# A change to a kernel

A Trainium2 kernel in raw Bass. Each change is traced through the code before it is run; then its result is given, and at the end why.

## The inputs

The reference program's inputs, by name, type and shape:

~~~text
x: float32 [3125, 32]
src: int32 [100000]
dst: int32 [100000]
edge_attr_3: float32 [100000, 3]
L0_gnn_w: float32 [4, 32, 32]
L0_gnn_fc_w: float32 [1, 64]
L0_gnn_fc_b: float32 [1]
L0_gnn_bias: float32 [32]
L1_gnn_Wq: float32 [32, 32]
L1_gnn_Wk: float32 [32, 32]
L1_gnn_Wv: float32 [32, 32]
L1_gnn_Wo: float32 [32, 32]
L2_gnn_W1: float32 [64, 32, 32]
L2_gnn_R1: float32 [32, 32]
L2_gnn_b1: float32 [32]
L2_gnn_g1: float32 [32]
L2_gnn_be1: float32 [32]
L2_gnn_W2: float32 [64, 32, 32]
L2_gnn_R2: float32 [32, 32]
L2_gnn_b2: float32 [32]
L2_gnn_g2: float32 [32]
L2_gnn_be2: float32 [32]
L2_gnn_W3: float32 [64, 32, 32]
L2_gnn_R3: float32 [32, 32]
L2_gnn_b3: float32 [32]
L2_gnn_g3: float32 [32]
L2_gnn_be3: float32 [32]
L3_gnn_Wq: float32 [4, 32, 32]
L3_gnn_Wk: float32 [4, 32, 32]
L3_gnn_Wv: float32 [4, 32, 32]
L3_gnn_Wout: float32 [32, 32]
~~~

## The kernel

This version passes the check below. Parts that the changes do not touch are left out, as marked.

~~~python
import concourse.bass as bass
from concourse import mybir
from contextlib import ExitStack
FP = mybir.dt.float32
BF = mybir.dt.bfloat16
I32 = mybir.dt.int32
U8 = mybir.dt.uint8
ALU = mybir.AluOpType
ACT = mybir.ActivationFunctionType
AX = mybir.AxisListType
P = 128
NODES = 3125
EDGES = 100000
F = 32
H = 4
NT = (NODES + P - 1) // P
# ... lines 17 to 21 left out
R = 8
MAXBLOCKS = (EDGES + R * NODES) // R
G = (MAXBLOCKS + P - 1) // P
NB = G * P
# ... lines 26 to 30 left out
class Chain:
    def __init__(self, eng, sem):
        self.eng, self.sem, self.n = eng, sem, 0
    def __call__(self, ins):
        ins.then_inc(self.sem, 1)
        self.n += 1
        self.eng.wait_ge(self.sem, self.n)
    def add(self, ins):
        ins.then_inc(self.sem, 1)
        self.n += 1
    def sync(self):
        self.eng.wait_ge(self.sem, self.n)
def build(nc, A, out, D, upto=99):
    ctx = ExitStack()
    with ctx:
        def sb(name, shape, dt=FP):
            return ctx.enter_context(nc.sbuf_tensor(name, shape, dt))
        def sem(name):
            return ctx.enter_context(nc.semaphore(name))
        bank = [ctx.enter_context(nc.psum_tensor(f"bank{i}", [P, 512], FP)) for i in range(8)]
        ident = sb("ident", [P, P])
        identb = sb("identb", [P, P], BF)
        iota_i = sb("iota_i", [P, P], I32)
        iota_b = sb("iota_b", [P, P], BF)
        below = sb("below", [P, P])
        above = sb("above", [P, P])
# ... lines 57 to 60 left out
        def carve(n, dt=FP, parts=P):
            k = n if dt in (FP, I32) else (n + 1) // 2
# ... lines 63 to 65 left out
        key_i = [carve(ET, I32, EP) for _ in range(2)]
# ... lines 67 to 70 left out
        tmp_i = carve(ET, I32, EP)
# ... lines 72 to 74 left out
        def carve2(n, dt=FP, parts=P):
            k = n if dt in (FP, I32) else (n + 1) // 2
# ... lines 77 to 90 left out
        pos_st = [sb(f"pos_st{u}", [EP, 2, EB], I32) for u in range(2)]
# ... lines 92 to 95 left out
        nblk_i = sb("nblk_i", [P, NT], I32)
        start = [sb(f"start{k}", [P, NT]) for k in range(2)]
        start_i = [sb(f"start_i{k}", [P, NT], I32) for k in range(2)]
        last_i = [sb(f"last_i{k}", [P, NT], I32) for k in range(2)]
        tot = sb("tot", [P, NT])
        zero = sb("zero", [P, 512])
# ... lines 102 to 104 left out
        s_load = sem("s_load"); s_const = sem("s_const"); s_pool = sem("s_pool")
        s_dve = sem("s_dve"); s_gate = sem("s_gate")
        s_fill = sem("s_fill"); s_filled = sem("s_filled"); s_keys = sem("s_keys")
        s_oh = sem("s_oh"); s_hist = sem("s_hist"); s_histall = sem("s_histall")
        s_nblk = sem("s_nblk"); s_prefix = sem("s_prefix"); s_start = sem("s_start")
        s_base0 = sem("s_base0"); s_flag = sem("s_flag")
        s_oh2 = sem("s_oh2"); s_T = sem("s_T"); s_ohT = sem("s_ohT"); s_key = sem("s_key")
        s_cp = [sem(f"s_cp{k}") for k in range(2)]; s_acc = [sem(f"s_acc{k}") for k in range(2)]
        s_look = sem("s_look"); s_rank = sem("s_rank"); s_pick = sem("s_pick"); s_bl = sem("s_bl"); s_pay = sem("s_pay")
        s_pos = sem("s_pos"); s_sc = [sem(f"s_sc{u}") for u in range(2)]
# ... lines 115 to 123 left out
        comb = sb("comb", [P, G * 32])
        fill0 = comb[:, 0:1024]
        lnm = sb("lnm", [P, NT])
# ... lines 127 to 145 stand in the diff
        w3 = sb("w3", [F, 3, H * F]); w3T = sb("w3T", [F, 3, H * F]); wout = sb("wout", [F, F])
        wqk = sb("wqk", [F, H * F]); wvo = sb("wvo", [F, H * F]); wvocat = sb("wvocat", [P, F])
        cw = sb("cw", [P, 16, F]); cr = sb("cr", [F, 3, F]); cb = sb("cb", [F, 9])
        sel = sb("sel", [H, 2, P]); sel_i = sb("sel_i", [H, 2, P], I32)
        mask = sb("mask", [P, P // R, 16]); mask_i = comb[:, 1024:1024 + 2 * P].bitcast(I32).rearrange("p (b k) -> p b k", b=P // R)
        prt_i = sb("prt_i", [P, 1], I32); prt_f = sb("prt_f", [P, 1])
# ... lines 152 to 167 left out
        m12 = [fill_all[:, u * 2048:(u + 1) * 2048].rearrange("p (j c) -> p j c", j=R) for u in range(2)]
# ... lines 169 to 174 left out
        bn = sb("bn", [F, 8])
        NW = 26
        s_slread = sem("s_slread"); s_yn = sem("s_yn")
# ... lines 178 to 184 stand in the diff
        s_tp = sem("s_tp"); s_tc = sem("s_tc"); s_tabr = sem("s_tabr"); s_tabw = sem("s_tabw")
        s_stage = sem("s_stage"); s_rows = [[sem(f"s_rows{l}_{u}") for u in range(2)] for l in range(6)]
        s_prod = sem("s_prod"); s_raw = sem("s_raw"); s_scored = sem("s_scored"); s_bmax = sem("s_bmax"); s_dif = sem("s_dif")
        s_exp = sem("s_exp"); s_ev = sem("s_ev"); s_den = sem("s_den"); s_wv = sem("s_wv"); s_part = sem("s_part")
        s_partT = sem("s_partT"); s_penr = sem("s_penr"); s_carry = sem("s_carry"); s_runmax = sem("s_runmax")
        s_dd = sem("s_dd"); s_ww = sem("s_ww"); s_w0 = sem("s_w0"); s_wx = sem("s_wx"); s_wE = sem("s_wE")
        s_den1 = sem("s_den1"); s_denS = sem("s_denS"); s_num1 = sem("s_num1"); s_numS = sem("s_numS")
        s_back = sem("s_back"); s_outst = sem("s_outst"); s_outw = [sem(f"s_outw{u}") for u in range(2)]
        s_comb = sem("s_comb"); s_norm = sem("s_norm"); s_aT = sem("s_aT"); s_aTc = sem("s_aTc"); s_fin = sem("s_fin")
        s_xb = sem("s_xb"); s_b12 = sem("s_b12"); s_m12 = sem("s_m12"); s_tb = sem("s_tb"); s_tsb = sem("s_tsb")
        s_msg = sem("s_msg"); s_agg = sem("s_agg"); s_y = sem("s_y"); s_yc = sem("s_yc"); s_bnv = sem("s_bnv"); s_bns = sem("s_bns")
        s_xT = sem("s_xT"); s_xTp = sem("s_xTp"); s_cw = sem("s_cw"); s_cwuse = sem("s_cwuse"); s_xout = sem("s_xout"); s_done = sem("s_done")
        CH = [(c, min(4, NT - c)) for c in range(0, NT, 4)]
        NCH = len(CH)
        ATT = {0: 0, 1: 1, 5: 2}
        CONV = {2: 0, 3: 1, 4: 2}
        TABF = {0: 36, 1: 64, 2: F, 3: F, 4: F, 5: F}
# ... lines 202 to 207 stand in the diff
            body(0, 0, 0)
            with eng.Fori(0, (G - 1) // 2) as i:
                body(2 * i + 1, 1, i)
                body(2 * i + 2, 0, i + 1)
        def batches(eng, body):
            body(0, 0)
            body(1, 1)
            with eng.Fori(1, SORTS // 2) as i:
# ... lines 216 to 219 left out
        def _(sp):
            n = 0
            for k, name in enumerate(("src", "dst")):
                sp.dma_start(key_i[k], A[name].rearrange("(p t) -> p t", p=EP)).then_inc(s_load, 16)
            with nc.allow_non_contiguous_dma(reason="single columns of a few small vectors"):
                W = []
                W.append(sp.dma_start(x[:, 0:NT - 1, :], A["x"][0:(NT - 1) * P, :].rearrange("(t p) f -> p t f", p=P)))
                W.append(sp.dma_start(w0[:, :, :], A["L0_gnn_w"].rearrange("h f o -> f h o")))
                W.append(sp.dma_start(w0cat[:, :], A["L0_gnn_w"].rearrange("h f o -> (h f) o")))
                W.append(sp.dma_start(fcw[:, :, :], A["L0_gnn_fc_w"].rearrange("a (s o) -> a s o", s=2).to_broadcast([F, 2, F])))
                W.append(sp.dma_start(fcb[:, :], A["L0_gnn_fc_b"].rearrange("(a b) -> a b", b=1).to_broadcast([P, 1])))
                W.append(sp.dma_start(bias0[:, :], A["L0_gnn_bias"].rearrange("(a b) -> a b", a=1).to_broadcast([P, F])))
                for i, name in enumerate(("Wk", "Wv", "Wq")):
                    W.append(sp.dma_start(wkvq[:, i * F:(i + 1) * F], A["L1_gnn_" + name]))
                W.append(sp.dma_start(wo[:, :], A["L1_gnn_Wo"]))
                for i, name in enumerate(("Wq", "Wk", "Wv")):
                    W.append(sp.dma_start(w3[:, i, :].rearrange("f (h o) -> f h o", h=H), A["L3_gnn_" + name].rearrange("h f o -> f h o")))
                W.append(sp.dma_start(wout[:, :], A["L3_gnn_Wout"]))
                for i in range(3):
                    W.append(sp.dma_start(cr[:, i, :], A[f"L2_gnn_R{i + 1}"]))
                    for j, name in enumerate(("b", "g", "be")):
                        W.append(sp.dma_start(cb[:, 3 * i + j:3 * i + j + 1], A[f"L2_gnn_{name}{i + 1}"].rearrange("(c a) -> c a", a=1)))
# ... lines 242 to 245 left out
                sp.dma_start(x[0:LASTN, NT - 1, :], A["x"][(NT - 1) * P:NODES, :]).then_inc(s_xl, 16)
            sp.dma_start(attr, A["edge_attr_3"].rearrange("(p t) c -> p (t c)", p=EP)).then_inc(s_load, 16)
            sp.wait_ge(s_fill, 4)
            sp.dma_start(D["slots0"].rearrange("(g c) a -> g (c a)", g=G), comb[0:G, 0:1024]).then_inc(s_filled, 16)
            sp.dma_start(D["slots1"].rearrange("(g c) a -> g (c a)", g=G), fill[0:G, :, :].rearrange("p c a -> p (c a)")).then_inc(s_filled, 16)
            for k in range(2):
                sp.dma_start(D[f"flags{k}"].rearrange("(g c) a -> g (c a)", g=G), zero[0:G, 0:P]).then_inc(s_filled, 16)
# ... lines 253 to 255 left out
            def load_groups(k):
                sp.dma_start(flg[:, :], D[f"flags{k}"].rearrange("(g p) a -> g (p a)", p=P)).then_inc(s_slots, 16)
                w = 4 if k else 1
                sp.dma_start(comb[:, 0:G * R * w].rearrange("p (g c) -> p g c", g=G),
# ... lines 260 to 269 stand in the diff
                rowsrc = (tab[:, 0:NT * f].rearrange("p (t c) -> p t c", c=f) if l in (0, 1) else h[:, :, :])
                sp.dma_start(D[f"tab{l}"][0:NT * P, :].rearrange("(t p) c -> p t c", p=P), rowsrc).then_inc(s_tabw, 16)
# ... lines 272 to 278 stand in the diff
                src = out_st if l in ATT else cout
                def store(g, u, o):
# ... lines 281 to 287 stand in the diff
            for l in range(LAYERS):
                if l < 2:
                    if l:
                        sp.wait_ge(s_done, 1)
                    load_groups(l)
                if l in CONV:
# ... lines 294 to 299 stand in the diff
            sp.dma_start(out[0:(NT - 1) * P, :].rearrange("(t p) f -> p t f", p=P), x[:, 0:NT - 1, :]).then_inc(s_xout, 16)
            sp.dma_start(out[(NT - 1) * P:NODES, :], x[0:LASTN, NT - 1, :]).then_inc(s_xout, 16)
            sp.wait_ge(s_xout, 32)
        @block.gpsimd
        def _(pool):
            c = Chain(pool, s_pool)
            c.add(nc.gpsimd.memset(ident[:, :], 0.0))
            c.add(nc.gpsimd.memset(below[:, :], 1.0))
            c.add(nc.gpsimd.memset(above[:, :], 1.0))
            c.add(nc.gpsimd.memset(ones[:, :], 1.0))
            c(nc.gpsimd.iota(iota_i[:, :], pattern=[[1, P]], base=0, channel_multiplier=0))
            nc.gpsimd.affine_select(out=ident[:, :], in_=ident[:, :], compare_op=ALU.not_equal, fill=1.0, base=0,
# ... lines 312 to 314 left out
            nc.gpsimd.affine_select(out=above[:, :], in_=above[:, :], compare_op=ALU.is_gt, fill=0.0, base=0,
# ... lines 316 to 320 left out
            nc.gpsimd.iota(prt_i[:, :], pattern=[[0, 1]], base=0, channel_multiplier=1).then_inc(s_const, 1)
# ... lines 322 to 331 left out
            for k in range(2):
                for t in range(NT):
                    n = P if t < NT - 1 else LASTN
                    pool.indirect_dma_start(
                        out=D[f"flags{k}"], out_offset=bass.IndirectOffsetOnAxis(ap=start_i[k][0:n, t:t + 1], axis=0),
                        in_=ones[0:n, 0:1], in_offset=None).then_inc(s_flag, 16)
            def scatter(g, u):
                gates[0] = g
                gate((s_pos, g + 1))
                for j in range(EB):
                    pool.indirect_dma_start(
                        out=D["slots1"], out_offset=bass.IndirectOffsetOnAxis(ap=pos_st[u][:, 1, j:j + 1], axis=0),
                        in_=pay_st[u][:, j, :], in_offset=None).then_inc(s_sc[u], 16)
                    pool.indirect_dma_start(
# ... lines 346 to 369 stand in the diff
                if l == 1:
                    pool.wait_ge(s_slread, 1)
                w = PF[l] + H if l in ATT else F
                for t in range(NT):
                    pool.indirect_dma_start(
                        out=comb[:, t * w:(t + 1) * w], out_offset=None, in_=D[f"blk{l}"],
                        in_offset=bass.IndirectOffsetOnAxis(ap=last_i[0 if l == 0 else 1][:, t:t + 1], axis=0)).then_inc(s_comb, 16)
        @block.vector
        def _(dve):
# ... lines 379 to 383 left out
            v.memset(zero[:, :], 0.0).then_inc(s_fill, 1)
            dve.wait_ge(s_const, 8)
            c.add(v.tensor_copy(identb[:, :], ident[:, :]))
            c.add(v.tensor_copy(iota_b[:, :], iota_i[:, :]))
            c(v.memset(onesb[:, :], 1.0))
            v.memset(x[:, NT - 1, :], 0.0).then_inc(s_xpad, 1)
            c.add(v.memset(eps[:, :], EPS))
# ... lines 391 to 396 stand in the diff
            dve.wait_ge(s_w, 16 * NW)
            for i in range(2):
                c(v.tensor_tensor(wtmp[:, :, :], w0[:, :, :], fcw[:, i:i + 1, :].to_broadcast([F, H, F]), ALU.mult))
# ... lines 400 to 411 left out
            def onehots(g, u, done):
                for k in range(2):
                    v.tensor_tensor(ohlo[k][u], iota_b[0:EP, None, :].to_broadcast([EP, EB, P]),
                                    lo_b[k][:, bass.ds(g * EB, EB)].unsqueeze(2).to_broadcast([EP, EB, P]),
                                    ALU.is_equal).then_inc(done, 1)
                    v.tensor_tensor(ohhi[k][u], iota_b[0:EP, None, 0:NT].to_broadcast([EP, EB, NT]),
                                    hi_b[k][:, bass.ds(g * EB, EB)].unsqueeze(2).to_broadcast([EP, EB, NT]),
                                    ALU.is_equal).then_inc(done, 1)
            def count(g, u):
                if not (isinstance(g, int) and g < 2):
# ... lines 422 to 425 left out
            for k in range(2):
# ... lines 427 to 435 left out
                c(v.tensor_tensor(start[k][:, :], start[k][:, :], tot[:, :], ALU.subtract))
# ... lines 437 to 443 left out
            def columns(g, u):
                onehots(g, u, s_oh2)
                for k in range(2):
                    v.tensor_copy(lo_st[u][:, k, :], lo_b[k][:, bass.ds(g * EB, EB)]).then_inc(s_oh2, 1)
                    v.tensor_scalar(hi_st[u][:, k, :], hi_b[k][:, bass.ds(g * EB, EB)], 128.0, None, ALU.mult).then_inc(s_oh2, 1)
                    v.tensor_copy(keys_st[u][:, k, :], key_f[k][:, bass.ds(g * EB, EB)]).then_inc(s_oh2, 1)
            def positions(g, u):
                dve.wait_ge(s_key, g + 1)
                for k in range(2):
                    for j in range(EB):
                        v.scalar_tensor_tensor(junk[:, k * EB + j, :], keyrow[k][j], keys_st[u][:, k, j:j + 1],
                                               below[0:EP, 0:EP], ALU.is_equal, ALU.mult,
# ... lines 456 to 463 left out
                if not (isinstance(g, int) and g < 2):
                    dve.wait_ge(s_sc[u], (g - u) * (EB * 16))
                v.tensor_copy(pay_st[u][:, :, :], payload[:, bass.ds(g * EB, EB), :]).then_inc(s_pay, 1)
                v.tensor_copy(srt_st[u][:, :], key_f[1][:, bass.ds(g * EB, EB)]).then_inc(s_pay, 1)
# ... lines 468 to 475 left out
            with dve.Fori(1, SORTS // 2) as i:
# ... lines 477 to 487 left out
            c(v.reciprocal(rcnt[:, :], rcnt[:, :]))
            dve.wait_ge(s_xl, 16)
# ... lines 490 to 501 stand in the diff
                c(v.tensor_scalar(valid[:, :, :], slot, float(DUMMY), None, ALU.is_lt))
                c(v.tensor_scalar(pen[:, :, :], valid[:, :, :], -1.0, BIG, ALU.add, ALU.mult))
                if k:
                    for n, (j, fld) in enumerate((j, fld) for j in range(R) for fld in range(4)):
                        dve.wait_ge(s_slT, n + 1)
                        dst = idx_c[:, 0:G, j] if fld == 0 else attr_c[:, fld - 1, :, j]
                        v.tensor_copy(dst, bank[4 + n % 2][:, 0:G]).then_inc(s_slc, 1)
                    dve.wait_ge(s_slc, 32)
# ... lines 510 to 515 left out
                        for kk in range(4):
                            c(v.tensor_scalar(line, a, -1.0, 1.0 + kk, ALU.mult, ALU.add))
                            c(v.scalar_tensor_tensor(hats[:, :, d, kk], a, 1.0 - kk, line, ALU.add, ALU.min))
# ... lines 519 to 525 stand in the diff
                c(v.tensor_reduce(lnm[:, :], x[:, :, :], AX.X, ALU.add))
                c(v.tensor_scalar(lnm[:, :], lnm[:, :], 1.0 / F, None, ALU.mult))
                c(v.tensor_tensor(cx, x[:, :, :], lnm[:, :].unsqueeze(2).to_broadcast([P, NT, F]), ALU.subtract))
# ... lines 529 to 533 left out
                c(v.tensor_tensor(cx, cx, lns[:, :].unsqueeze(2).to_broadcast([P, NT, F]), ALU.mult))
# ... lines 535 to 540 left out
            def node_tables(l):
                a, f, q, w = ATT[l], TABF[l], QF[l], WAYS[l]
# ... lines 543 to 557 left out
                        v.tensor_copy(qt[:, t:t + m, F:], ps[:, :, F:]).then_inc(s_tc, 1)
                dve.wait_ge(s_tc, 2 * NCH * (a + 1))
                c.sync()
# ... lines 561 to 571 stand in the diff
                    dve.wait_ge(s_stage, l * (G + 2))
                for u in range(2):
                    stage(l, u, u)
# ... lines 575 to 582 stand in the diff
                        v.scalar_tensor_tensor(sc_[:, :, :], dif[:, :, :], 0.2, dif[:, :, :], ALU.mult, ALU.max).then_inc(s_raw, 1)
                    elif l == 1:
                        pr = prod[:, 0:R * F].rearrange("p (r c) -> p r c", c=F)
                        v.tensor_tensor(pr, X[:, :, 0:F], Q.unsqueeze(1).to_broadcast([P, R, F]), ALU.mult).then_inc(s_prod, 1)
                        dve.wait_ge(s_prod, n)
                        v.tensor_reduce(sc_[:, :, :].rearrange("p r h -> p (r h)"), prod[:, 0:R * F].rearrange("p (a c) -> p a c", c=F // H), AX.X, ALU.add).then_inc(s_raw, 1)
                    else:
                        pr = prod[:, :].rearrange("p (r h c) -> p r h c", h=H, c=F)
                        v.tensor_tensor(pr, X.unsqueeze(2).to_broadcast([P, R, H, F]),
                                        Q.rearrange("p (h c) -> p h c", h=H).unsqueeze(1).to_broadcast([P, R, H, F]), ALU.mult).then_inc(s_prod, 1)
# ... lines 593 to 595 left out
                    v.tensor_tensor(sc_[:, :, :], sc_[:, :, :], pen[:, bass.ds(g, 1), :].rearrange("p a r -> p (a r)").unsqueeze(2).to_broadcast([P, R, H]), ALU.add).then_inc(s_scored, 1)
                    dve.wait_ge(s_scored, n)
                    if not (isinstance(g, int) and g == 0 and a == 0):
# ... lines 599 to 601 left out
                    v.tensor_tensor(dif[:, :, :], sc_[:, :, :], stat[:, H:2 * H].unsqueeze(1).to_broadcast([P, R, H]), ALU.subtract).then_inc(s_dif, 1)
                def weigh(g, u):
                    n = a * G + g + 1
                    dve.wait_ge(s_exp, n)
                    v.tensor_tensor(ex[:, :, :], ex[:, :, :], valid[:, bass.ds(g, 1), :].rearrange("p a r -> p (a r)").unsqueeze(2).to_broadcast([P, R, H]), ALU.mult).then_inc(s_ev, 1)
                    dve.wait_ge(s_ev, n)
                    v.tensor_reduce(stat[:, 0:H], ex[:, :, :].rearrange("p r h -> p h r"), AX.X, ALU.add).then_inc(s_den, 1)
                def sums(g, u):
                    n = a * G + g + 1
                    X = rows[u][:, 0:R * f].rearrange("p (r c) -> p r c", c=f)
                    if l == 1:
                        pr = prod[:, 0:R * F].rearrange("p (r h c) -> p r h c", h=H, c=F // H)
                        v.tensor_tensor(pr, X[:, :, F:2 * F].rearrange("p r (h c) -> p r h c", h=H),
                                        ex[:, :, :].unsqueeze(3).to_broadcast([P, R, H, F // H]), ALU.mult).then_inc(s_wv, 1)
                        dve.wait_ge(s_wv, n)
                        v.tensor_reduce(part[:, 0:F], prod[:, 0:R * F].rearrange("p (r c) -> p c r", c=F), AX.X, ALU.add).then_inc(s_part, 1)
                    else:
                        pr = prod[:, :].rearrange("p (r h c) -> p r h c", h=H, c=F)
                        v.tensor_tensor(pr, X[:, :, 0:F].unsqueeze(2).to_broadcast([P, R, H, F]),
                                        ex[:, :, :].unsqueeze(3).to_broadcast([P, R, H, F]), ALU.mult).then_inc(s_wv, 1)
# ... lines 622 to 625 left out
                def carry_max(g):
                    n = a * G + g + 1
                    sm = same[0:H, bass.ds(g * P, P)]
# ... lines 629 to 635 left out
                    v.tensor_tensor(dd[:, 0, :], bank[1][0:H, P:2 * P], runmax[:, 1:P + 1], ALU.subtract).then_inc(s_dd, 1)
                    v.tensor_tensor(dd[:, 1, :], runmax[:, 0:P], runmax[:, 1:P + 1], ALU.subtract).then_inc(s_dd, 1)
                    dve.wait_ge(s_dd, 3 * n - 1)
                    v.tensor_scalar(dd[:, 1, :], dd[:, 1, :], 0.0, None, ALU.min).then_inc(s_dd, 1)
                def carry_den(g, u):
                    n = a * G + g + 1
                    sm = same[0:H, bass.ds(g * P, P)]
# ... lines 643 to 656 left out
                def body(g, u, o):
                    scores(g, u, o)
                    carry_max(g - 1)
                    weigh(g, u)
                    carry_den(g - 1, 1 - u)
                    sums(g, u)
                    carry_num(g - 1, 1 - u)
# ... lines 664 to 672 left out
            def attention_nodes(l):
# ... lines 674 to 680 left out
                for hh in range(H):
                    m = pf // H
                    v.tensor_tensor(cm[:, :, hh * m:(hh + 1) * m], cm[:, :, hh * m:(hh + 1) * m],
                                    cm[:, :, pf + hh:pf + hh + 1].to_broadcast([P, NT, m]), ALU.mult).then_inc(s_norm, 1)
# ... lines 685 to 689 left out
                if l == 0:
                    v.tensor_tensor(x[:, :, :], x[:, :, :], bias0[:, None, :].to_broadcast([P, NT, F]), ALU.add).then_inc(s_done, 1)
# ... lines 692 to 694 left out
            def convolution(l):
                q = CONV[l]
                dve.wait_ge(s_stage, l * (G + 2))
# ... lines 698 to 700 left out
                def body(g, u, o):
                    n = q * G + g + 1
                    X = rows[u][:, 0:R * F].rearrange("p (j c) -> p j c", c=F)
                    hat = hats[:, bass.ds(g * R, R), :, :]
                    if not (isinstance(g, int) and g < 2 and q == 0):
                        dve.wait_ge(s_tb, n - 2)
                    v.tensor_tensor(b12[:, :, :].rearrange("p j (b a) -> p j b a", b=4),
                                    hat[:, :, 2, :].unsqueeze(3).to_broadcast([P, R, 4, 4]),
                                    hat[:, :, 1, :].unsqueeze(2).to_broadcast([P, R, 4, 4]), ALU.mult).then_inc(s_b12, 1)
                    dve.wait_ge(s_b12, n)
                    v.tensor_tensor(m12[u].rearrange("p j (b k) -> p j b k", k=16), b12[:, :, :].unsqueeze(2).to_broadcast([P, R, P // R, 16]),
                                    mask[:, :, :].unsqueeze(1).to_broadcast([P, R, P // R, 16]), ALU.mult).then_inc(s_m12, 1)
                    dve.wait_ge(s_rows[l][u], (o + 1) * (R * 16))
                    v.tensor_tensor(xb[u], X.unsqueeze(2).to_broadcast([P, R, 4, F]),
                                    hat[:, :, 0, :].unsqueeze(3).to_broadcast([P, R, 4, F]), ALU.mult).then_inc(s_xb, 1)
                    dve.wait_ge(s_xb, n)
                    stage(l, g + 2, u)
                    if not (isinstance(g, int) and g < 2):
                        scan(g - 2, u)
                def scan(g, u):
                    n = q * G + g + 1
                    dve.wait_ge(s_msg, n)
# ... lines 723 to 736 left out
            def conv_nodes(l):
# ... lines 738 to 741 left out
                v.tensor_tensor(cm, cm, rcnt[:, :].unsqueeze(2).to_broadcast([P, NT, F]), ALU.mult).then_inc(s_yn, 1)
# ... lines 743 to 752 left out
                v.tensor_scalar(var, var, 1.0 / NODES, None, ALU.mult).then_inc(s_bnv, 1)
# ... lines 754 to 765 left out
            for l in range(LAYERS):
# ... lines 767 to 772 left out
                if l in ATT:
# ... lines 774 to 780 left out
        def _(pe):
            mm = nc.tensor.matmul
            pe.wait_ge(s_fill, 4)
            for k in range(2):
                mm(hist[k], zero[:, 0:P], zero[:, 0:NT], start=True, stop=False)
            def count(g, u):
                pe.wait_ge(s_oh, 4 * g + 4)
                for k in range(2):
                    for j in range(EB):
                        last = mm(hist[k], ohlo[k][u][:, j, :], ohhi[k][u][:, j, :], start=False, stop=False)
                last.then_inc(s_hist, 1)
            batches(pe, count)
            for k in range(2):
                mm(hist[k], zero[:, 0:P], zero[:, 0:NT], start=False, stop=True).then_inc(s_histall, 1)
            for k in range(2):
# ... lines 796 to 798 left out
                mm(bank[3][:, 0:NT], above[:, :], nblk[k][:, :], start=True, stop=True)
                mm(bank[3][:, NT:2 * NT], ones[:, :], nblk[k][:, :], start=True, stop=True).then_inc(s_prefix, 1)
            pe.wait_ge(s_start, 2)
            for k in range(2):
                mm(hist[k], ident[:, :], start[k][:, :], start=True, stop=True).then_inc(s_acc[k], 1)
            def rank(g, u):
                first = isinstance(g, int) and g == 0
                pe.wait_ge(s_oh2, 10 * g + 10)
                for k in range(2):
                    if k or not first:
# ... lines 809 to 812 left out
                for j in range(EB):
                    for k in range(2):
                        pe.wait_ge(s_cp[k], EB * g + j + 1)
                        mm(hist[k], ohlo[k][u][:, j, :], ohhi[k][u][:, j, :], start=False, stop=True,
                           skip_group_check=True).then_inc(s_acc[k], 1)
                if not first:
                    pe.wait_ge(s_pick, 2 * g)
                for k in range(2):
                    pe.wait_ge(s_ohT, 2 * g + k + 1)
                    for j in range(EB):
                        last = mm(look[k][:, j, :], ohloT[k][:, j, :], base_sb[k][:, j, :], start=True, stop=True)
                    last.then_inc(s_look, 1)
                if not first:
                    pe.wait_ge(s_rank, 16 * g)
                for k in range(2):
                    for j in range(EB):
                        lo = lo_st[u][:, k, j:j + 1].to_broadcast([EP, EP])
                        hi = hi_st[u][:, k, j:j + 1].to_broadcast([EP, EP])
                        mm(keyrow[k][j], lo, identb[0:EP, 0:EP], start=True, stop=False)
                        last = mm(keyrow[k][j], hi, identb[0:EP, 0:EP], start=False, stop=True)
                last.then_inc(s_key, 1)
            batches(pe, rank)
            tr = nc.tensor.transpose
            def bank_ours(i):
                mm(bank[i][0:F, 0:1], zero[:, 0:F], zero[:, 0:1], start=True, stop=True)
            pe.wait_ge(s_wT, 3)
            pe.wait_ge(s_rank, 16 * SORTS)
            for hh in range(H):
                one = slice(hh * F, (hh + 1) * F)
                mm(bank[3][0:F, hh * F:(hh + 1) * F], w3T[:, 0, one], w3T[:, 1, one], start=True, stop=True)
                last = mm(bank[3][0:F, P + hh * F:P + (hh + 1) * F], w3T[:, 2, one], wout[:, :], start=True, stop=True)
            last.then_inc(s_wp, 1)
            def prepare(k):
# ... lines 846 to 854 stand in the diff
                        if n >= 2:
                            pe.wait_ge(s_slc, n - 1)
                        view = fill_all[0:G, j * 512:(j + 1) * 512].rearrange("g (s c) -> g s c", c=4)
                        tr(bank[4 + n % 2][:, 0:G], view[:, :, fld], ident[0:G, 0:G]).then_inc(s_slT, 1)
            def h_transposed(n):
                pe.wait_ge(s_h, n + 1)
                for i, (t, m) in enumerate(CH):
                    if i >= 2:
                        pe.wait_ge(s_hTc, NCH * n + i - 1)
                    for k in range(m):
                        last = tr(bank[4 + i % 2][0:F, k * P:(k + 1) * P], h[:, t + k, :], ident[:, :])
                    last.then_inc(s_hTp, 1)
            def node_tables(l):
                a, w = ATT[l], WAYS[l]
                wt = {0: wa, 1: wkvq, 5: wqk}[l]
                pe.wait_ge(s_hTc, NCH * ((0, 1, 2, 5).index(l) + 1))
                for i, (t, m) in enumerate(CH):
                    if i >= 2:
                        pe.wait_ge(s_tc, 2 * NCH * a + 2 * (i - 1))
                    for k in range(m):
                        last = mm(bank[6 + i % 2][:, k * w:(k + 1) * w], hT[:, (t + k) * P:(t + k + 1) * P], wt[:, :], start=True, stop=True)
# ... lines 876 to 881 stand in the diff
                    pe.wait_ge(s_part, n)
                    tr(bank[0][0:pf, 0:P], part[:, 0:pf], ident[:, :])
                    tr(bank[1][0:H, 0:P], stat[:, 0:H], ident[:, :])
                    tr(bank[1][0:H, P:2 * P], stat[:, H:2 * H], ident[:, :]).then_inc(s_partT, 1)
                def outward(g, u):
                    n = a * G + g + 1
                    pe.wait_ge(s_w0, n)
                    mm(bank[2][:, 0:2 * P], sel[:, 0 if pf == P else 1, :], ww[:, :, :].rearrange("p a b -> p (a b)"),
# ... lines 890 to 892 left out
                    if not (isinstance(g, int) and g == 0):
                        pe.wait_ge(s_outst, l * G + g)
                    if pf < P:
# ... lines 896 to 910 stand in the diff
                w = pf + H
                wt = {0: w0cat, 1: wo, 5: wvocat}[l]
                cm = comb[:, 0:NT * w].rearrange("p (t c) -> p t c", c=w)
                pe.wait_ge(s_norm, 4 * (a + 1))
                pe.wait_ge(s_vod, 64)
                def products(i):
                    t, m = CH[i]
                    pe.wait_ge(s_aTc, NCH * a + i + 1)
                    for k in range(m):
                        n = t + k
                        last = mm(bank[6 + n // 16][:, (n % 16) * F:(n % 16 + 1) * F], aT[i % 2][0:pf, k * P:(k + 1) * P], wt[:, :], start=True, stop=True)
                    return last
                for i, (t, m) in enumerate(CH):
                    for k in range(m):
                        last = tr(bank[4 + i % 2][0:pf, k * P:(k + 1) * P], cm[:, t + k, 0:pf], ident[:, :])
# ... lines 926 to 929 left out
            def convolution(l):
                q = CONV[l]
                pe.wait_ge(s_cw, 16 * (q + 1))
                def outer(g, u):
# ... lines 934 to 936 left out
                    if not (isinstance(g, int) and g == 0):
                        pe.wait_ge(s_tsb, n - 1)
                    for j in range(R):
                        last = mm(bank[4 + j // 2][:, (j % 2) * 2 * P:(j % 2 + 1) * 2 * P], xb[u][:, j, :, :].rearrange("p k c -> p (k c)"),
                                  m12[u][:, j, :], start=True, stop=True)
                    last.then_inc(s_tb, 1)
                def weights(g, u):
                    n = q * G + g + 1
                    pe.wait_ge(s_tsb, n)
                    if not (isinstance(g, int) and g == 0):
                        pe.wait_ge(s_agg, n - 1)
                    for k in range(16):
                        last = mm(bank[2][0:F, 0:P], cw[:, k, :], tsb[u][:, k, :], start=(k == 0), stop=(k == 15))
                    last.then_inc(s_msg, 1)
                def back(g, u):
                    n = q * G + g + 1
                    pe.wait_ge(s_agg, n)
                    if not (isinstance(g, int) and g == 0):
                        pe.wait_ge(s_outst, l * G + g)
                    bank_ours(3)
                    tr(bank[3][:, 0:F], aggS[u][:, :], ident[0:F, 0:F]).then_inc(s_back, 1)
                def body(g, u, o):
                    outer(g, u)
                    if not (isinstance(g, int) and g == 0):
                        weights(g - 1, 1 - u)
                        if not (isinstance(g, int) and g == 1):
                            back(g - 2, u)
# ... lines 964 to 966 left out
                with pe.Fori(1, (G - 1) // 2) as i:
# ... lines 968 to 972 left out
            def conv_nodes(l):
# ... lines 974 to 976 left out
                for i, (t, m) in enumerate(CH):
                    if i >= 2:
                        pe.wait_ge(s_yc, NCH * q + i - 1)
                    last = mm(bank[4 + i % 2][0:F, 0:m * P], cr[:, q, :], hT[:, t * P:(t + m) * P], start=True, stop=False)
                    for k in range(m):
                        last = mm(bank[4 + i % 2][0:F, k * P:(k + 1) * P], cm[:, t + k, :], ident[:, :], start=False, stop=(k == m - 1))
                    last.then_inc(s_y, 1)
                pe.wait_ge(s_xT, q + 1)
                for i, (t, m) in enumerate(((0, 16), (16, NT - 16))):
                    for k in range(m):
                        last = tr(bank[6 + i][:, k * F:(k + 1) * F], hT[:, (t + k) * P:(t + k + 1) * P], ident[0:F, 0:F])
# ... lines 988 to 1003 left out
        def _(act):
            def rank(g, u):
                first = isinstance(g, int) and g == 0
# ... lines 1007 to 1021 left out
            def attention(l):
# ... lines 1023 to 1035 left out
                def outs(g, u, o):
                    act.wait_ge(s_back, l * G + g + 1)
                    if not (isinstance(g, int) and g < 2):
                        act.wait_ge(s_outw[u], 16 * (per(u) * l + o))
                    elif l:
                        act.wait_ge(s_outw[u], 16 * per(u) * l)
                    cp(out_st[u][:, 0:pf + H], bank[3][:, 0:pf + H], ACT.Copy).then_inc(s_outst, 1)
                def body(g, u, o):
                    exps(g)
                    carries(g - 1)
                    outs(g - 2, u, o - 1)
                    spread(g - 1)
# ... lines 1048 to 1053 left out
                with act.Fori(2, (G - 1) // 2) as i:
# ... lines 1055 to 1061 left out
            def attention_nodes(l):
                a, pf = ATT[l], PF[l]
# ... lines 1064 to 1066 left out
            def convolution(l):
                q = CONV[l]
                def body(g, u, o):
                    n = q * G + g + 1
                    act.wait_ge(s_tb, n)
                    if not (isinstance(g, int) and g < 2):
                        act.wait_ge(s_msg, n - 2)
                    view = tsb[u].rearrange("p k n -> p n k")
                    for b in range(4):
                        last = cp(view[:, 32 * b:32 * b + 32, :], bank[4 + b][:, :].rearrange("p (n k) -> p n k", k=16), ACT.Copy)
                    last.then_inc(s_tsb, 1)
                    if not (isinstance(g, int) and g < 2):
                        outs(g - 2, u, o - 1)
                def outs(g, u, o):
                    act.wait_ge(s_back, l * G + g + 1)
                    if isinstance(g, int) and g < 2:
                        act.wait_ge(s_outw[u], 16 * per(u) * l)
                    else:
                        act.wait_ge(s_outw[u], 16 * (per(u) * l + o))
# ... lines 1086 to 1090 left out
                with act.Fori(2, (G - 1) // 2) as i:
# ... lines 1092 to 1104 left out
            for l in range(LAYERS):
                if l in (0, 1, 2, 5):
                    layernorm((0, 1, 2, 5).index(l))
                if l in ATT:
# ... lines 1109 to 1113 left out
LAYERS = 6
_NAMES = ["x", "src", "dst", "edge_attr_3"]
_SCRATCH = {
# ... lines 1117 to 1123 stand in the diff
    import numpy as np
    import concourse.bacc as bacc
    from concourse.bass_utils import run_bass_kernel_spmd as run
    nc = bacc.Bacc("TRN2", target_bir_lowering=False, num_devices=1)
    arrays, A = {}, {}
    for n, v in inputs.items():
        a = np.ascontiguousarray(v)
        arrays["in_" + n] = a
        A[n] = nc.dram_tensor("in_" + n, a.shape, mybir.dt.from_np(a.dtype), kind="ExternalInput").ap()
# ... lines 1133 to 1138 stand in the diff
~~~

## The check

Each version is built for the chip and then run in the instruction-level simulator with its race detector on. The run must end, and the outputs must be finite and agree with the reference within bounds. A version can fail by a data race, a semaphore race, a deadlock, NaN or inf, wrong values, a read of memory that it has not written, or a refusal by the build. The simulator fills memory that was never written with NaN and refuses most reads of bytes that still belong to an earlier tile.

## Change 1, to the kernel above

~~~diff
--- before.py
+++ after.py
@@ -127,19 +127,24 @@
         lns = sb("lns", [P, NT])
         rcnt = sb("rcnt", [P, NT])
         eps = sb("eps", [P, 1])
-        idx_a = sb("idx_a", [P, G + 2, R + 1], I32)
+        idx_a = sb("idx_a", [P, G + 2, R], I32)
         idx_c = sb("idx_c", [P, G + 2, R], I32)
         valid = sb("valid", [P, G, R])
         pen = sb("pen", [P, G, R])
         same = sb("same", [F, NB], U8)
-        idx_st = [sb(f"idx_st{u}", [P, R + 1], I32) for u in range(2)]
+        idx_st = [sb(f"idx_st{u}", [P, R], I32) for u in range(2)]
         rows = [sb(f"rows{u}", [P, R * 64]) for u in range(2)]
-        qrow = [sb(f"qrow{u}", [P, P]) for u in range(2)]
+        window = [sb(f"window{u}", [P, P]) for u in range(2)]
+        spread_q = [sb(f"spread_q{u}", [P, P]) for u in range(2)]
+        loc_g = sb("loc_g", [G, P], U8)
+        first_i = sb("first_i", [G, 1], I32)
+        part_f = sb("part_f", [P, 1])
         flg = sb("flg", [G, P])
         cum = sb("cum", [G, P])
-        nodeid = sb("nodeid", [G, P])
+        starts_g = sb("starts_g", [G, 1])
         same_g = sb("same_g", [G, P], U8)
         fill_all = fill[:, :, :].rearrange("p c a -> p (c a)")
+        loc = fill_all.bitcast(U8)[:, 0:(G + 2) * P]
         w0 = sb("w0", [F, H, F]); w0cat = sb("w0cat", [P, F]); fcw = sb("fcw", [F, 2, F]); fcb = sb("fcb", [P, 1])
         bias0 = sb("bias0", [P, F]); wa = sb("wa", [F, 2 * H]); wtmp = sb("wtmp", [F, H, F])
         wkvq = sb("wkvq", [F, 3 * F]); wo = sb("wo", [F, F])
@@ -178,7 +183,7 @@
         done_of = {0: 1, 1: 2, 4: 3, 5: 4}
         s_xpad = sem("s_xpad"); s_xl = sem("s_xl")
         s_w = sem("s_w"); s_sel = sem("s_sel"); s_prep = sem("s_prep"); s_off = sem("s_off"); s_nid = sem("s_nid")
-        s_nidT = sem("s_nidT"); s_same = sem("s_same"); s_samew = sem("s_samew"); s_samer = sem("s_samer"); s_slots = sem("s_slots")
+        s_first = sem("s_first"); s_win = [sem(f"s_win{u}") for u in range(2)]; s_E = sem("s_E"); s_q = sem("s_q"); s_same = sem("s_same"); s_samew = sem("s_samew"); s_samer = sem("s_samer"); s_slots = sem("s_slots")
         s_wT = sem("s_wT"); s_wp = sem("s_wp"); s_vo = sem("s_vo"); s_vod = sem("s_vod")
         s_slT = sem("s_slT"); s_slc = sem("s_slc")
         s_var = sem("s_var"); s_std = sem("s_std"); s_h = sem("s_h"); s_hTp = sem("s_hTp"); s_hTc = sem("s_hTc")
@@ -202,6 +207,7 @@
         QF = {0: H, 1: F, 5: H * F}
         PF = {0: P, 1: F, 5: P}
         WAYS = {0: 2 * H, 1: 3 * F, 5: H * F}
+        tabw = {l: sum(64 if m in ATT else 32 for m in range(l + 1)) for l in range(LAYERS)}
         def per(u):
             return G // 2 + (1 - u)
         def groups(eng, body):
@@ -260,10 +266,18 @@
                              D[f"slots{k}"].rearrange("(g p r) a -> p g (r a)", p=P, r=R)).then_inc(s_slots, 16)
                 if k:
                     sp.dma_start(fill_all[0:G, :], D["slots1"].rearrange("(g c) a -> g (c a)", g=G)).then_inc(s_slots, 16)
-                sp.wait_ge(s_same, k + 1)
+                sp.wait_ge(s_same, 2 * (k + 1))
                 sp.dma_start(D[f"same{k}"].rearrange("(g p) -> g p", p=P), same_g[:, :]).then_inc(s_samew, 16)
-                sp.wait_ge(s_samew, 16 * (k + 1))
+                sp.dma_start(D[f"loc{k}"].rearrange("(g p) -> g p", p=P), loc_g[:, :]).then_inc(s_samew, 16)
+                sp.wait_ge(s_nid, k + 1)
+                sp.dma_start(D[f"first{k}"].rearrange("(g a) -> g a", a=1), first_i[:, :]).then_inc(s_samew, 16)
+                sp.wait_ge(s_samew, 48 * (k + 1))
                 sp.dma_start(same[:, :], D[f"same{k}"].rearrange("(a n) -> a n", a=1).to_broadcast([F, NB])).then_inc(s_samer, 16)
+                if k:
+                    sp.wait_ge(s_slc, 32)
+                load_loc(k)
+            def load_loc(k):
+                sp.dma_start(loc[:, 0:NB], D[f"loc{k}"].rearrange("(a n) -> a n", a=1).to_broadcast([P, NB])).then_inc(s_samer, 16)
             def tables(l):
                 sp.wait_ge(s_tabr, l + 1)
                 f = TABF[l]
@@ -272,7 +286,8 @@
                 sp.dma_start(D[f"tab{l}"][NT * P:NT * P + 1, :], zero[0:1, 0:f]).then_inc(s_tabw, 16)
                 if l in QF:
                     q = QF[l]
-                    sp.dma_start(D[f"q{l}"].rearrange("(t p) c -> p t c", p=P),
+                    sp.dma_start(D[f"q{l}"][NT * P:, :], zero[:, 0:q]).then_inc(s_tabw, 16)
+                    sp.dma_start(D[f"q{l}"][0:NT * P, :].rearrange("(t p) c -> p t c", p=P),
                                  wide[:, 0:NT * q].rearrange("p (t c) -> p t c", c=q)).then_inc(s_tabw, 16)
             def blocks_out(l):
                 w = PF[l] + H if l in ATT else F
@@ -281,7 +296,27 @@
                     sp.wait_ge(s_outst, l * G + g + 1)
                     sp.dma_start(D[f"blk{l}"].rearrange("(g p) c -> g p c", p=P)[bass.ds(g, 1), :, :].rearrange("a p c -> (a p) c"),
                                  src[u][:, 0:w]).then_inc(s_outw[u], 16)
-                groups(sp, store)
+                def fetch(g, u, o):
+                    k = 0 if l == 0 else 1
+                    n0 = sp.value_load(D[f"first{k}"].rearrange("(a g) -> a g", a=1)[:, bass.ds(g, 1)], min_val=0, max_val=NODES - 1)
+                    if not (isinstance(g, int) and g < 2):
+                        sp.wait_ge(s_q, ATT[l] * G + g - 1)
+                    sp.dma_start(window[u][:, 0:QF[l]], D[f"q{l}"][bass.ds(n0, P), :]).then_inc(s_win[u], 16)
+                if l not in ATT:
+                    groups(sp, store)
+                    return
+                sp.wait_ge(s_tabw, tabw[l])
+                fetch(0, 0, 0)
+                fetch(1, 1, 0)
+                store(0, 0, 0)
+                with sp.Fori(1, (G - 1) // 2) as i:
+                    fetch(2 * i, 0, i)
+                    store(2 * i - 1, 1, i - 1)
+                    fetch(2 * i + 1, 1, i)
+                    store(2 * i, 0, i)
+                fetch(G - 1, 0, (G - 1) // 2)
+                store(G - 2, 1, (G - 3) // 2)
+                store(G - 1, 0, (G - 1) // 2)
             sp.wait_ge(s_vo, 1)
             for hh in range(H):
                 sp.dma_start(wvocat[hh * F:(hh + 1) * F, :], wvo[:, hh * F:(hh + 1) * F]).then_inc(s_vod, 16)
@@ -294,6 +329,9 @@
                     if CONV[l]:
                         sp.wait_ge(s_msg, CONV[l] * G)
                     sp.dma_start(cw[:, :, :], A[f"L2_gnn_W{CONV[l] + 1}"].rearrange("(k q) c o -> (q c) k o", q=4)).then_inc(s_cw, 16)
+                if l == 5:
+                    sp.wait_ge(s_msg, 3 * G)
+                    load_loc(1)
                 tables(l)
                 blocks_out(l)
             sp.wait_ge(s_done, LAYERS if LAYERS < 3 else max(2, LAYERS - 2))
@@ -346,24 +384,18 @@
                         out=D["slots0"], out_offset=bass.IndirectOffsetOnAxis(ap=pos_st[u][:, 0, j:j + 1], axis=0),
                         in_=srt_st[u][:, j:j + 1], in_offset=None).then_inc(s_sc[u], 16)
             batches(pool, scatter)
-            tabw = 0
             for l in range(LAYERS):
-                tabw += 48 if l in ATT else 32
                 def gather(g, u, o):
                     gates[0] = SORTS + l * G + g
                     need = [(s_stage, l * (G + 2) + g + 1)]
                     if isinstance(g, int) and g == 0:
-                        need.append((s_tabw, tabw))
+                        need.append((s_tabw, tabw[l]))
                     gate(*need)
                     f = TABF[l]
                     for r in range(R):
                         pool.indirect_dma_start(
                             out=rows[u][:, r * f:(r + 1) * f], out_offset=None, in_=D[f"tab{l}"],
                             in_offset=bass.IndirectOffsetOnAxis(ap=idx_st[u][:, r:r + 1], axis=0)).then_inc(s_rows[l][u], 16)
-                    if l in QF:
-                        pool.indirect_dma_start(
-                            out=qrow[u][:, 0:QF[l]], out_offset=None, in_=D[f"q{l}"],
-                            in_offset=bass.IndirectOffsetOnAxis(ap=idx_st[u][:, R:R + 1], axis=0)).then_inc(s_rows[l][u], 16)
                 groups(pool, gather)
                 pool.wait_ge(s_outw[0], 16 * (G // 2 + 1) * (l + 1))
                 pool.wait_ge(s_outw[1], 16 * (G // 2) * (l + 1))
@@ -391,6 +423,7 @@
             c.add(v.memset(idx_a[:, G:G + 2, :], 0))
             c(v.memset(idx_c[:, G:G + 2, :], 0))
             c.add(v.tensor_single_scalar(sel[:, :, :], sel_i[:, :, :], 0.0, op=ALU.is_equal))
+            c(v.tensor_copy(part_f[:, :], prt_i[:, :]))
             c(v.tensor_single_scalar(prt_i[:, :], prt_i[:, :], R.bit_length() - 1, op=ALU.arith_shift_right))
             c(v.tensor_copy(prt_f[:, :], prt_i[:, :]))
             c(v.tensor_scalar(mask[:, :, :], mask_i, prt_f[:, 0:1], None, ALU.is_equal))
@@ -490,12 +523,11 @@
             def prepare(k):
                 dve.wait_ge(s_slots, 32 if k == 0 else 80)
                 c(v.tensor_tensor_scan(cum[:, :], ones[0:G, :], flg[:, :], 0.0, ALU.mult, ALU.add))
+                v.tensor_copy(starts_g[:, :], cum[:, P - 1:P]).then_inc(s_prep, 1)
                 v.tensor_scalar(same_g[:, :], flg[:, :], -1.0, 1.0, ALU.mult, ALU.add).then_inc(s_same, 1)
-                v.tensor_copy(nodeid[:, 0:1], cum[:, P - 1:P]).then_inc(s_prep, 1)
+                v.tensor_scalar(loc_g[:, :], cum[:, :], cum[:, 0:1], None, ALU.subtract).then_inc(s_same, 1)
                 dve.wait_ge(s_off, k + 1)
-                v.tensor_scalar(nodeid[:, :], cum[:, :], bank[3][0:G, 0:1], -1.0, ALU.add, ALU.add).then_inc(s_nid, 1)
-                dve.wait_ge(s_nidT, k + 1)
-                c.add(v.tensor_copy(idx_a[:, 0:G, R], bank[3][:, 0:G]))
+                v.tensor_scalar(first_i[:, :], cum[:, 0:1], bank[3][0:G, 0:1], -1.0, ALU.add, ALU.add).then_inc(s_nid, 1)
                 w = 4 if k else 1
                 slot = comb[:, 0:G * R * w].rearrange("p (g r c) -> p g r c", r=R, c=w)[:, :, :, 0]
                 c.add(v.tensor_copy(idx_a[:, 0:G, 0:R], slot))
@@ -519,7 +551,7 @@
                     hf = work[:, 0:G * R * 12]
                     v.tensor_scalar(hf, hf, 0.0, None, ALU.max).then_inc(s_slread, 1)
                     dve.wait_ge(s_slread, 1)
-                dve.wait_ge(s_samer, 16 * (k + 1))
+                dve.wait_ge(s_samer, 32 * (k + 1))
             def layernorm(n):
                 cx = comb[:, 0:NT * F].rearrange("p (t f) -> p t f", f=F)
                 sq = wide[:, 0:NT * F].rearrange("p (t f) -> p t f", f=F)
@@ -561,11 +593,16 @@
                 v.memset(runmax[:, P:P + 1], -BIG).then_inc(s_tabr, 1)
             def stage(l, g, u):
                 base = l * (G + 2)
-                src, n = (idx_a, R + 1) if l in ATT else (idx_c, R)
-                v.tensor_copy(idx_st[u][:, 0:n], src[:, bass.ds(g, 1), :].rearrange("p a c -> p (a c)")).then_inc(s_stage, 1)
+                src = idx_a if l in ATT else idx_c
+                if l in ATT:
+                    v.tensor_scalar(spread_q[u][:, :], loc[:, bass.ds(g * P, P)], part_f[:, 0:1], None, ALU.is_equal).then_inc(s_E, 1)
+                v.tensor_copy(idx_st[u][:, :], src[:, bass.ds(g, 1), :].rearrange("p a c -> p (a c)")).then_inc(s_stage, 1)
             def attention(l):
                 a, f, q, pf = ATT[l], TABF[l], QF[l], PF[l]
                 dve.wait_ge(s_tabr, l + 1)
+                if l == 5:
+                    dve.wait_ge(s_samer, 80)
+                c.add(v.memset(loc[:, NB:], 0))
                 c.add(v.memset(numS[1][:, P - 1:P], 0.0))
                 c(v.memset(denS[1][:, P - 1:P], 0.0))
                 if l:
@@ -575,8 +612,9 @@
                 def scores(g, u, o):
                     n = a * G + g + 1
                     X = rows[u][:, 0:R * f].rearrange("p (r c) -> p r c", c=f)
-                    Q = qrow[u][:, 0:q]
-                    dve.wait_ge(s_rows[l][u], (o + 1) * ((R + 1) * 16))
+                    Q = bank[4 + u][:, 0:q]
+                    dve.wait_ge(s_q, n)
+                    dve.wait_ge(s_rows[l][u], (o + 1) * (R * 16))
                     if l == 0:
                         v.tensor_tensor(dif[:, :, :], X[:, :, F:F + H], Q.unsqueeze(1).to_broadcast([P, R, H]), ALU.add).then_inc(s_prod, 1)
                         dve.wait_ge(s_prod, n)
@@ -846,9 +884,7 @@
                 pe.wait_ge(s_prep, k + 1)
                 if k == 0:
                     pe.wait_ge(s_vo, 1)
-                mm(bank[3][0:G, 0:1], above[0:G, 0:G], nodeid[:, 0:1], start=True, stop=True).then_inc(s_off, 1)
-                pe.wait_ge(s_nid, k + 1)
-                tr(bank[3][:, 0:G], nodeid[:, :], ident[0:G, 0:G]).then_inc(s_nidT, 1)
+                mm(bank[3][0:G, 0:1], above[0:G, 0:G], starts_g[:, :], start=True, stop=True).then_inc(s_off, 1)
                 if k:
                     pe.wait_ge(s_slots, 80)
                     for n, (j, fld) in enumerate((j, fld) for j in range(R) for fld in range(4)):
@@ -876,6 +912,10 @@
                     last.then_inc(s_tp, 1)
             def attention(l):
                 a, pf = ATT[l], PF[l]
+                def query(g, u, o):
+                    pe.wait_ge(s_win[u], 16 * (a * per(u) + o + 1))
+                    pe.wait_ge(s_E, a * (G + 2) + g + 1)
+                    mm(bank[4 + u][:, 0:QF[l]], spread_q[u][:, :], window[u][:, 0:QF[l]], start=True, stop=True).then_inc(s_q, 1)
                 def inward(g):
                     n = a * G + g + 1
                     pe.wait_ge(s_den, n)
@@ -896,15 +936,17 @@
                         bank_ours(3)
                     tr(bank[3][:, 0:pf], numS[u][0:pf, :], ident[0:pf, 0:pf])
                     tr(bank[3][:, pf:pf + H], denS[u][:, :], ident[0:H, 0:H]).then_inc(s_back, 1)
-                def body(g, u):
+                def body(g, u, o):
+                    query(g, u, o)
                     outward(g - 1, 1 - u)
                     inward(g)
+                query(0, 0, 0)
                 inward(0)
-                body(1, 1)
-                body(2, 0)
+                body(1, 1, 0)
+                body(2, 0, 1)
                 with pe.Fori(1, (G - 1) // 2) as i:
-                    body(2 * i + 1, 1)
-                    body(2 * i + 2, 0)
+                    body(2 * i + 1, 1, i)
+                    body(2 * i + 2, 0, i + 1)
                 outward(G - 1, 0)
             def attention_nodes(l):
                 a, pf = ATT[l], PF[l]
@@ -1117,7 +1159,7 @@
     "slots0": (NB * R, 1), "slots1": (NB * R, 4), "flags0": (NB, 1), "flags1": (NB, 1),
     "tab0": (DUMMY + 1, 36), "tab1": (DUMMY + 1, 64), "tab2": (DUMMY + 1, F), "tab3": (DUMMY + 1, F),
     "tab4": (DUMMY + 1, F), "tab5": (DUMMY + 1, F),
-    "q0": (NT * P, H), "q1": (NT * P, F), "q5": (NT * P, P),
+    "q0": ((NT + 1) * P, H), "q1": ((NT + 1) * P, F), "q5": ((NT + 1) * P, P),
     "blk0": (NB, P + H), "blk1": (NB, F + H), "blk2": (NB, F), "blk3": (NB, F), "blk4": (NB, F), "blk5": (NB, P + H),
 }
 def kernel(**inputs):
@@ -1133,6 +1175,8 @@
     D = {n: nc.dram_tensor("d_" + n, s, FP, kind="Internal").ap() for n, s in _SCRATCH.items()}
     for k in range(2):
         D[f"same{k}"] = nc.dram_tensor(f"d_same{k}", (NB,), U8, kind="Internal").ap()
+        D[f"loc{k}"] = nc.dram_tensor(f"d_loc{k}", (NB,), U8, kind="Internal").ap()
+        D[f"first{k}"] = nc.dram_tensor(f"d_first{k}", (G,), I32, kind="Internal").ap()
     o = nc.dram_tensor("out", (NODES, F), FP, kind="ExternalOutput").ap()
     build(nc, A, o, D)
     return run(nc, [arrays], core_ids=[0]).results[0]["out"]
~~~

### Trace

1. Hunks in order.
 - Allocations: idx_a and idx_st lose a column. qrow becomes window[2]. spread_q[2], loc_g, first_i, part_f and starts_g are new, and nodeid goes. `loc` is a U8 view of fill_all.
 - Semaphores: s_nidT goes; s_first, s_win[2], s_E and s_q come.
 - tabw becomes a dict.
 - SP load_groups adds the loc and first stores and load_loc. SP tables adds a zero tail on q. SP blocks_out adds fetch. SP reloads loc at l == 5.
 - Pool drops the query gather.
 - DVE: part_f, prepare, the s_samer count, stage, attention and scores change.
 - PE: prepare drops a transpose; attention adds query into bank[4 + u].
 - q tables grow to (NT+1)*P rows; DRAM loc and first are new.

2. Numbers: NT = 25, MAXBLOCKS = 15625, G = 123, NB = 15744. `loc` spans 125*128 = 16000 bytes. A slots1 row holds 1024*4 floats = 16384 bytes of fill_all, so loc fits. Per partition the change adds 1024 + 128 + 4 + 4 + 4 bytes and drops 512 + 500 + 8, about 150 more before padding. Net semaphores are four more; the printed names come to roughly 130.

3. Is the one-hot the same gather? `first_i` = cum[:,0] + offset - 1 is the node of the group's first block, and `loc_g` = cum - cum[:,0] lies in 0..127. `spread_q[u]` compares loc, equal on every partition, with part_f, the partition number. The matmul `spread_q[u].T @ window[u]` then puts row first+loc on each block, the old nodeid. part_f is copied from prt_i with `c(...)` before the in-place shift, so it holds 0..127.

4. Window bounds: n0 is at most 3124, so the last row is 3251; q now has 26*128 = 3328 rows. Rows 0..3199 come from wide, and rows 3200..3327 from `zero[:, 0:q]`. SP waits `tabw[l]` before fetch. The tables make two increments of 16 for a CONV layer and four for ATT, matching 32 and 64. Unwritten rows do not occur.

5. prepare across k. cum is fenced by `c(scan)`. `s_same` rises twice per k and SP waits 2(k+1). `s_nid` guards first_i. s_samew gets three DMAs, 48 per k, all awaited. At k = 1 the small tiles are rewritten only after s_slots 80, whose DMAs SP issues after its wait for 48. The scalar from bank[3] was already read in this form; I32 and U8 outputs go to SBUF. PE now reads starts_g after s_prep. The removed s_nidT wait guarded only the removed transpose copy.

6. loc lifetime. l = 0: load_loc(0) is the second of two s_samer DMAs, and DVE waits 32. l = 1: SP waits s_done 1 before overwriting fill_all with slots1, so layer 0's stages are past. Then `sp.wait_ge(s_slc, 32)` precedes load_loc(1), so PE's transposes of view have finished; DVE waits 64. l = 2..4: m12 overwrites loc. l = 5: SP waits s_msg 3*G; PE's m12 readers precede the last weights. DVE waits 80 before staging. Bytes 15744..15999 are zeroed by the memset each time, and `c(v.memset(denS...` waits for it before stage(0). Trips g = 123 and 124 therefore read defined bytes. Whether lines 57 to 70 or 152 to 174 put another view in fill is not shown.

7. s_E: each attention makes G+2 = 125 stages, and PE waits a*125+g+1. s_win: per(0) = 62, per(1) = 61. For g = 0, 1, 2, 3 o is 0, 0, 1, 1, so waits are 16, 16, 32, 32 at a = 0. A middle trip i = 30 gives query 61 with o = 30 and 62 with o = 31. The last gives 122 with o = 61: 16*62. At a = 1 the even base is 62*16, matching.

8. Reuse. fetch(g) waits s_q a*G+g-1, which is query g-2 complete, so window[u] is free. At l = 1 and 5 the first two fetches follow the previous layers' outputs. spread_q[u] for g+2 is staged from sums(g); its call is in an omitted line, but `dve.wait_ge(s_q, n)` heads scores, which comes before sums, so query g has read it. Can query(g+2) overwrite bank[4+u] under DVE? It waits for s_E of g+2, issued in sums(g). At l = 0 and l = 1 s_prod n was awaited in print; the stage position is omitted for every layer. Neighbouring groups use different banks, and attention otherwise prints banks 0 to 3. Earlier users of 4 and 5 are closed by s_hTc and s_slc.

9. Deadlock? store(g) needs outward(g), which PE issues in body(g+1) after query(g+1), which needs fetch(g+1). SP runs fetch 0, fetch 1, store 0, fetch 2, store 1, fetch 3, store 2. The middle trip i = 30 is fetch 60, store 59, fetch 61, store 60. The tail is fetch 122, store 121, store 122. Each store is one behind the needed fetch. scores(g) needs query(g), which precedes outward(g-1), and outward(g-1) needs carry_max(g-1), which follows scores(g). PE reaches query(g) after inward(g-1), fed by sums(g-1). The cycle is open.

10. Gather counts: Pool now raises s_rows by R*16 = 128 per group, and scores waits (o+1)*128, as convolution does. idx_st is copied whole from an R-wide source, so shapes agree.

11. Operand rules. scores reads one tensor from PSUM and X from SBUF, within the single-PSUM-input limit in the Trainium skill's PSUM page. Query output is at most 128 fp32 columns, one bank, `start=True`. Q's U8 compare has an fp32 pointer scalar.

12. Builder questions. The first store moves one element per partition outside `allow_non_contiguous_dma`, whose reason names single columns. Its last dim after "(g a) -> g a" has size one and no stride gap, but the builder's test is not shown. value_load reads a DRAM address indexed by the loop. SP awaited s_samew, so the bytes exist. The Trainium skill mentions a `tensor_load` with a floor near 600 ns but does not say what value_load accepts.

13. No printed line fails. The riskiest access is loc inside fill_all, closed by the s_slc 32, s_msg 3*G and s_samer waits. The remaining doubts are a build refusal over the DRAM load or single-column store, then a hidden alias of fill. A pass is the likelier result.

Verdict before the run: it passes the check (chance of passing: 70 in 100).

### Result

The version deadlocked.

~~~text
DeadlockException: Deadlock detected!
simulate(): machine quiescent with 14 timeline(s) still parked — deadlock:
  Core 0: DVE waits for PE, PE waits for SP, SP waits for ACT, ACT waits for DVE.
  The program has branches, so an instruction said to be still to come may never run.
  Core 0: DVE is stuck at I-7258 (FusedRegOps, just before kernel.py:619): s_q (Sem145) is 2 and must be >= 3. PE I-4879 (Matmult, kernel.py:918) would add 1, but comes 1 instruction after I-4878, where PE is stuck; 12 more instruc
~~~

## Trying a fix

DVE waits for `s_q` 3 and finds 2: `scores(2)` of layer 0 lacks query(2). PE's own wait, one instruction earlier, is not printed because the message is cut; the PE-for-SP link points to `s_win[0]`, so fetch(2) is missing. SP issues fetch 0, fetch 1, store 0, then fetch 2, and store(0) waits for `s_outst` 1. ACT raises that in `outs(0)`, which its printed `body` runs for group 2, after `exps(2)`; the latter likely waits on `scores(2)`. So store(g) needs fetch(g+2), not fetch(g+1) as step 9 held. The added SP order in `blocks_out` set this off, and its loop repeats it. SP must issue fetch(g+2) before store(g). Moving only the fetches leaves the old ACT and PE pipeline untouched.

~~~diff
--- before.py
+++ after.py
@@ -309,11 +309,11 @@
                 fetch(0, 0, 0)
                 fetch(1, 1, 0)
+                fetch(2, 0, 1)
                 store(0, 0, 0)
                 with sp.Fori(1, (G - 1) // 2) as i:
-                    fetch(2 * i, 0, i)
+                    fetch(2 * i + 1, 1, i)
                     store(2 * i - 1, 1, i - 1)
-                    fetch(2 * i + 1, 1, i)
+                    fetch(2 * i + 2, 0, i + 1)
                     store(2 * i, 0, i)
-                fetch(G - 1, 0, (G - 1) // 2)
                 store(G - 2, 1, (G - 3) // 2)
                 store(G - 1, 0, (G - 1) // 2)
~~~

fetch(2) waits only for query(0), so query(2), `scores(2)` and `outs(0)` can follow while store(0) waits. The loop, i from 1 to 60, fetches 3 to 122 and stores 1 to 120; the tail stores 121 and 122. Each group is fetched and stored once, and the `s_q` wait still frees `window[u]`. The remaining risk is a fault the deadlock hid: a race on `bank[4 + u]`, or an unprinted view of `fill` under `loc`. Chance of passing: 80 in 100.

The patched version passed the check.

The run confirms that every group of all three attention layers now gets through, and neither the feared race on `bank[4 + u]` nor an alias under `loc` showed; the patched version was not run on a chip. The patch cures the fault: it adds no wait and gives up no part of the change. That ACT runs `body` for group 2, and what `exps` waits for, rest on left-out lines; the pass agrees with both readings.

## Why change 1 failed

The deciding rule comes from the code's order. ACT's `body` puts `outs(g - 2, u, o - 1)` after `exps(g)`, so a queue that issues the fetches as well as the stores must have issued fetch(g+2), where there is such a group, before it waits in store(g). Each loop fetch in the repair waits for query g-2 and stands behind store(g-3), which needs nothing later than fetch(g-1), already issued, so the cycle is gone at every trip.

Before the change `blocks_out` only stored, and Pool, a queue apart, gathered the queries. A chip would hang too (not run): the Trainium skill's page on debugging hangs names unsatisfiable semaphore waits.

The trace in hindsight. Step 9 went wrong. It wrote "store(g) needs outward(g), which PE issues in body(g+1) after query(g+1), which needs fetch(g+1)", and concluded "Each store is one behind the needed fetch". That took PE's production of `s_back` as the end of the chain.

But store waits for `s_outst`, which ACT raises, and no step walked ACT's queue. Writing ACT's printed `body` beside SP's order would have shown the store standing in front of a fetch that it needs. The first sentence quoted is true but stops short; "Each store is one behind the needed fetch" and "The cycle is open" are false, since the needed fetch is that of group g+2.

Steps 4 and 7, which counted the `q` rows, `s_E` and `s_win`, hold. Step 12's doubts over the store and `value_load` did not materialise: the program was built and ran, and the patched version leaves those lines alone. Step 13's "No printed line fails" and its forecast fell with step 9.

To carry over. When loads are added to a queue that also drains a software pipeline's results, trace each store's semaphore through the engine that raises it and the engines that it waits for, and count how many groups they run ahead, on work that needs the loads, before it is raised; while the queue is shared and those engines keep their order, the loads must be issued that far ahead of the store.
